# A change to a kernel

A Trainium2 kernel in raw Bass. Each change is traced through the code before it is run; then its result is given, and at the end why.

## The inputs

From the reference program:

~~~python
kernel_name = 'mk_gnn_preln_d2_gnn_r64_96c50f'
~~~

The reference program's inputs, by name, type and shape:

~~~text
x: float32 [50000, 128]
src: int32 [12500]
dst: int32 [12500]
edge_attr_128: float32 [12500, 128]
edge_weight1: float32 [12500, 1]
L0_gnn_W_in: float32 [128, 128]
L0_gnn_b_in: float32 [128]
L0_gnn_Wq: float32 [2, 128, 128]
L0_gnn_bq: float32 [2, 128]
L0_gnn_Wk: float32 [2, 128, 128]
L0_gnn_bk: float32 [2, 128]
L0_gnn_Wv: float32 [2, 128, 128]
L0_gnn_bv: float32 [2, 128]
L0_gnn_We: float32 [2, 1, 128]
L0_gnn_Wskip: float32 [2, 128, 128]
L0_gnn_bskip: float32 [2, 128]
L0_gnn_Wbeta: float32 [2, 384, 1]
L0_gnn_bn_gamma: float32 [2, 128]
L0_gnn_bn_beta: float32 [2, 128]
L1_gnn_u: float32 [64, 128]
L1_gnn_W1a: float32 [256, 256]
L1_gnn_b1a: float32 [256]
L1_gnn_W1b: float32 [256, 128]
L1_gnn_b1b: float32 [128]
L1_gnn_W2a: float32 [384, 256]
L1_gnn_b2a: float32 [256]
L1_gnn_W2b: float32 [256, 128]
L1_gnn_b2b: float32 [128]
~~~

## The kernel

This version passes the check below. Parts that the changes do not touch are left out, as marked.

~~~python
from collections import namedtuple
from contextlib import ExitStack, contextmanager
import concourse.bass as bass
from concourse import mybir
ALU = mybir.AluOpType
ACT = mybir.ActivationFunctionType
F32 = mybir.dt.float32
I32 = mybir.dt.int32
NODES, EDGES, D, HEADS, LAYERS = 50000, 12500, 128, 4, 2
HD = D // HEADS
TILE, TILES = 125, 4
CH = TILE * TILES
NCHUNK, ECHUNK = NODES // CH, EDGES // CH
# ... lines 14 to 21 left out
def made(k):
    return k + AHEAD + 1
# ... lines 24 to 40 left out
def phase(nc, name, also=()):
# ... lines 42 to 50 left out
    with ExitStack() as ctx:
        yield Group(
            sb=lambda n, s, d=F32: ctx.enter_context(nc.sbuf_tensor(f"{name}_{n}", s, d)),
            ps=lambda n, s=(128, 512): ctx.enter_context(nc.psum_tensor(f"{name}_{n}", list(s), F32)),
# ... lines 55 to 62 left out
def hold(sp, seen, sem, value):
    sp.wait_ge(sem, value)
# ... lines 65 to 68 left out
    return table[:, bass.ds(col0, n)]
def pair_rows(table, row0):
    return table[bass.ds(row0, 2 * CH), :].rearrange("(c p j) f -> p c (j f)", c=2, j=TILES)
def pair(buf, q):
    return buf[:, 2 * q:2 * q + 2].rearrange("p c j f -> p c (j f)")
def pair_cols(buf, q):
    return buf[:, 2 * q:2 * q + 2].rearrange("p c e -> p (c e)")
def move_rows(eng, out, in_, sem, n=16):
    eng.dma_start(out[0:SPLIT], in_[0:SPLIT]).then_inc(sem, n)
    eng.dma_start(out[SPLIT:TILE], in_[SPLIT:TILE]).then_inc(sem, n)
def flat(buf, q):
    return buf[:, q].rearrange("p j f -> p (j f)")
def tile_cols(t, j, ordered):
    return t[:, j:CH:TILES] if ordered else t[:, j * TILE:(j + 1) * TILE]
def by_tile(ps):
    return ps[:, 0:CH].rearrange("f (j p) -> f j p", j=TILES)
def in_order(t, ordered):
    return t.rearrange("f (p j) -> f j p", j=TILES) if ordered else t.rearrange("f (j p) -> f j p", j=TILES)
def prepare(nc, a, w, scratch, early):
    with phase(nc, "prep") as ph, nc.Block() as block:
        loaded, ones_made, pool_made = ph.count("loaded"), ph.count("ones_made"), ph.count("pool_made")
        dve_made, pe_made, dst_loaded, flags_made = (ph.count(n) for n in ("dve_made", "pe_made", "dst_loaded", "flags_made"))
        beta3 = ph.sb("beta3", [128, LAYERS, 3])
        wskipT = ph.sb("wskipT", [128, LAYERS, D])
        gate_x = ph.sb("gate_x", [128, LAYERS, D])
        gate_cols = ph.sb("gate_cols", [128, LAYERS, 2])
# ... lines 95 to 101 stand in the diff
        cont, endi, ident_map = early.cont, early.endi, early.ident_map
        ps = ph.ps("small")
        psg = ph.ps("gate")
        n_loads = []
        @block.sync
        def _(sp):
            def load(dst, src):
                sp.dma_start(dst, src).then_inc(loaded, 16)
                n_loads.append(1)
            load(w.W_in[:], a["L0_gnn_W_in"])
            for l in range(LAYERS):
                load(w.Wskip[:, l], a["L0_gnn_Wskip"][l])
            load(w2u[:], a["L1_gnn_W2a"][256:384])
            for l in range(LAYERS):
                load(w.Wq[:, l], a["L0_gnn_Wq"][l])
                load(w.Wk[:, l], a["L0_gnn_Wk"][l])
                load(w.Wv[:, l], a["L0_gnn_Wv"][l])
            load(w.W1a[:], a["L1_gnn_W1a"].rearrange("(b k) m -> k b m", k=128))
            load(w.W1b[:], a["L1_gnn_W1b"].rearrange("(b k) m -> k b m", k=128))
            load(w.W2a[:], a["L1_gnn_W2a"][0:256].rearrange("(b k) m -> k b m", k=128))
            load(w.W2b[:], a["L1_gnn_W2b"].rearrange("(b k) m -> k b m", k=128))
            sp.wait_ge(flags_made, 1)
            sp.dma_start(scratch.ct[0:1, 0:EDGES].rearrange("o (c e) -> (o c) e", e=CH), cont[:, 0:CH]).then_inc(early.flagged, 16)
            sp.dma_start(scratch.ct[0:1, EDGES:EDGES + 1], cont[ECHUNK - 1:ECHUNK, CH:CH + 1]).then_inc(early.flagged, 16)
            sp.wait_ge(pool_made, 2)
            sp.dma_start(scratch.node_map.rearrange("(p n) w -> p (n w)", p=TILE), ident_map[:].rearrange("p n w -> p (n w)")).then_inc(early.written, 16)
# ... lines 128 to 130 left out
        def _(act):
# ... lines 132 to 136 left out
            with nc.allow_non_contiguous_dma(reason="one word a partition"):
# ... lines 138 to 141 left out
                load(w.bskip[:], a["L0_gnn_bskip"].rearrange("l f -> f l"))
# ... lines 143 to 156 left out
        def _(pool):
            pool.memset(win[:], -1).then_inc(pool_made, 1)
            pool.memset(ones[:], 1.0).then_inc(ones_made, 1)
            pool.memset(w.ident[:], 0.0).then_inc(ones_made, 1)
            pool.memset(w.heads[:], 0.0).then_inc(ones_made, 1)
            pool.memset(w.blocks[:], 0.0).then_inc(ones_made, 1)
# ... lines 163 to 166 left out
            pool.affine_select(out=w.ident[:], in_=w.ident[:], compare_op=ALU.not_equal, fill=1.0, base=0,
# ... lines 168 to 170 left out
        def _(dve):
# ... lines 172 to 181 left out
            for h in range(HEADS):
                dve.memset(w.heads[h * HD:(h + 1) * HD, h * HD + 31:h * HD + 32], float(HD) ** -0.5)
                dve.memset(w.blocks[h * HD:(h + 1) * HD, h * HD:(h + 1) * HD], 1.0)
            for l in range(LAYERS):
                after(dve.tensor_tensor(gate_cols[:, l, 0:1], beta3[:, l, 0:1], beta3[:, l, 2:3], ALU.add))
                after(dve.tensor_tensor(gate_cols[:, l, 1:2], beta3[:, l, 1:2], beta3[:, l, 2:3], ALU.subtract))
                after(dve.tensor_scalar(w.gate_out[:, l], ones[:], gate_cols[:, l, 0:1], None, ALU.mult))
                after(dve.tensor_scalar(gate_x[:, l], ones[:], gate_cols[:, l, 1:2], None, ALU.mult))
# ... lines 190 to 192 left out
            after(dve.tensor_copy(w.gate_h[:].rearrange("p l f -> p (l f)"), psg[:, 0:LAYERS * D]))
# ... lines 194 to 201 left out
        def _(pe):
            pe.wait_ge(loaded, all_loaded)
            pe.wait_ge(ones_made, 8)
            for l in range(LAYERS):
                last = pe.transpose(ps[:, l * D:(l + 1) * D], w.Wskip[:, l], w.ident[:])
            last.then_inc(pe_made, 1)
            pe.wait_ge(dve_made, 4 * LAYERS + 1)
            for l in range(LAYERS):
                pe.matmul(psg[:, l * D:(l + 1) * D], wskipT[:, l], gate_x[:, l], start=True, stop=True)
                pe.matmul(psg[:, LAYERS * D + l:LAYERS * D + l + 1], gate_x[:, l], w.bskip[:, l:l + 1], start=True, stop=True)
# ... lines 212 to 225 left out
def norm_relu(act, xn, x, rstd, nb, sem):
    for j in range(x.shape[1]):
        last = act.activation(xn[:, j], x[:, j], ACT.Relu, bias=nb[:, j:j + 1], scale=rstd[:, j:j + 1])
    last.then_inc(sem, 1)
def to_T(pe, ps, rows, ident, sem):
    for j in range(TILES):
        last = pe.transpose(ps[:, j * TILE:(j + 1) * TILE], rows[:, j], ident[0:TILE, 0:TILE])
    last.then_inc(sem, 1)
def to_rows(pe, ps, t, ident, ordered, sem):
    for j in range(TILES):
        last = pe.transpose(ps[0:TILE, j * D:(j + 1) * D], tile_cols(t, j, ordered), ident[:])
    last.then_inc(sem, 1)
def first_layer_in(nc, a, w, scratch, early):
# ... lines 239 to 241 left out
    with phase(nc, "first", (early.written, early.flagged)) as ph:
# ... lines 243 to 250 left out
        h0, sig = ph.sb("h0", [128, 2, CH]), ph.sb("sig", [128, 2, CH])
        h1, y = ph.sb("h1", [128, U, CH]), ph.sb("y", [128, U, CH])
        cont, ywn = ph.sb("cont", [128, 2, CH]), ph.sb("ywn", [128, CH])
        psT, psW, psX, psZ = ([ph.ps(f"{n}{s}") for s in range(2)] for n in ("psT", "psW", "psX", "psZ"))
# ... lines 255 to 258 left out
        names = "stats seen aggr rstd nb xn xT h0 w_in h1 xz sig y ystats ywn"
# ... lines 260 to 276 left out
        with nc.Block() as block:
            @block.sync
            def _(sp):
# ... lines 280 to 313 left out
                steps(chunks, [(-6, load_index), (0, load), (3, store_x), (9, load_flags), (15, store_h), (18, store_y)])
# ... lines 315 to 322 left out
            def _(pool):
# ... lines 324 to 337 left out
                steps(chunks, [(0, fetch)])
            @block.vector
            def _(dve):
# ... lines 341 to 372 left out
                def make_h1(k):
# ... lines 374 to 377 left out
                    if q != SRC:
                        dve.wait_ge(m.xz, kept(k, U))
                    dve.wait_ge(h1_stored[q], 16 * (k // U) + 16)
                    dve.tensor_scalar(h1[:, q], psW[k % 2][:, 0:CH], w.b_in[:, 0:1], 0.0, ALU.add, ALU.max).then_inc(h1_sem(q), 1)
                def make_y(k):
# ... lines 383 to 385 left out
                    dve.wait_ge(m.sig, kept(k))
                    dve.wait_ge(m.ystats, kept(k, U))
                    dve.wait_ge(y_stored[q], 16 * (k // U) + 16)
                    dve.scalar_tensor_tensor(out=y[:, q], in0=psX[k % 2][:, 0:CH], scalar=w.bskip[:, 0:1],
                                             in1=sig[:, k % 2], op0=ALU.add, op1=ALU.mult).then_inc(m.y, 1)
                def ystats(k):
# ... lines 392 to 394 left out
                    if q < DST:
                        dve.wait_ge(m.y, kept(k))
                        i = 4 * r + q
                        dve.bn_stats(w.ystats[:, i * 6:i * 6 + 6], y[:, q]).then_inc(m.ystats, 1)
# ... lines 399 to 401 left out
                    dve.wait_ge(m.ystats, kept(k, 1))
                    dve.scalar_tensor_tensor(out=ywn[:], in0=cont[:, r % 2], scalar=-1.0, in1=y[:, q], op0=ALU.add, op1=ALU.mult).then_inc(m.ywn, 1)
                    dve.wait_ge(m.ywn, made(r))
                    dve.bn_stats(w.wends[:, r * 6:r * 6 + 6], ywn[:]).then_inc(m.ystats, 1)
                steps(chunks, [(14, make_h1), (2, stats), (17, make_y), (2, aggr), (18, ystats), (3, inverse_root)])
            @block.tensor
            def _(pe):
                def turn(k):
                    pe.wait_ge(m.xn, made(k))
                    pe.wait_ge(m.h0, made(k - 2))
                    to_T(pe, psT[k % 2], xn[:, k % 2], w.ident, m.xT)
# ... lines 413 to 416 left out
                def skip(k):
# ... lines 418 to 422 left out
                    pe.matmul(psZ[k % 2][:, 0:CH], w.gate_h[:, 0], h1[:, q], start=True, stop=True)
                    pe.matmul(psX[k % 2][:, 0:CH], w.Wskip[:, 0], h1[:, q], start=True, stop=True).then_inc(m.xz, 1)
                steps(chunks, [(11, turn), (13, first), (15, skip)])
            @block.scalar
            def _(act):
                def make_xn(k):
                    act.wait_ge(m.nb, made(k // U))
                    act.wait_ge(m.xT, made(k - 2))
                    q, s = k % U, k // U % 2
                    norm_relu(act, xn[:, k % 2], x[:, k % X], rstd[:, s, q * TILES:(q + 1) * TILES], nb[:, s, q * TILES:(q + 1) * TILES], m.xn)
                def make_h0(k):
                    act.wait_ge(m.xT, made(k))
                    act.wait_ge(m.w_in, made(k - 2))
                    if k % U < DST:
                        act.activation(h0[:, k % 2], psT[k % 2][:, 0:CH], ACT.Identity).then_inc(m.h0, 1)
                    else:
                        act.activation(by_edge(h0[:, k % 2]), by_tile(psT[k % 2]), ACT.Identity).then_inc(m.h0, 1)
                def make_h1(k):
# ... lines 441 to 444 left out
                    act.wait_ge(m.xz, kept(k, U))
                    act.wait_ge(h1_stored[q], 16 * (k // U) + 16)
                    act.activation(h1[:, q], psW[k % 2][:, 0:CH], ACT.Relu, bias=w.b_in[:, 0:1]).then_inc(h1_sem(q), 1)
                def make_sig(k):
                    if k % U == SRC:
                        return
                    act.wait_ge(m.xz, kept(k))
                    act.wait_ge(m.y, kept(k, 2))
                    act.activation(sig[:, k % 2], psZ[k % 2][:, 0:CH], ACT.Sigmoid, bias=w.gate_b[:, 0:1]).then_inc(m.sig, 1)
                steps(chunks, [(12, make_h0), (14, make_h1), (10, make_xn), (16, make_sig)])
def batch_norm_params(nc, w, l):
    with phase(nc, f"bn{l}") as ph, nc.Block() as block:
# ... lines 457 to 463 left out
        def _(dve):
# ... lines 465 to 470 left out
            after(dve.bn_aggr(agg[:, 0], w.ystats[:]))
# ... lines 472 to 475 left out
            after(dve.tensor_tensor(tmp[:, 0:1], agg[:, 1, 0:1], agg[:, 2, 0:1], ALU.subtract))
            after(dve.scalar_tensor_tensor(out=tmp[:, 1:2], in0=tmp[:, 0:1], scalar=ratio, in1=agg[:, 0, 0:1], op0=ALU.mult, op1=ALU.add))
            after(dve.tensor_tensor(tmp[:, 2:3], sq[:, 2:3], sq[:, 1:2], ALU.subtract))
            after(dve.scalar_tensor_tensor(out=tmp[:, 3:4], in0=tmp[:, 2:3], scalar=ratio, in1=sq[:, 0:1], op0=ALU.mult, op1=ALU.add))
            after(dve.tensor_tensor(tmp[:, 4:5], tmp[:, 1:2], tmp[:, 1:2], ALU.mult))
            after(dve.tensor_tensor(tmp[:, 5:6], tmp[:, 3:4], tmp[:, 4:5], ALU.subtract))
# ... lines 482 to 486 left out
            after(dve.tensor_tensor(w.bn[:, 1:2], w.beta[:, l:l + 1], tmp[:, 6:7], ALU.subtract))
# ... lines 488 to 491 left out
def dense_second(nc, a, w, scratch):
    U = 8
    with phase(nc, "second") as ph:
# ... lines 495 to 499 left out
        sig = ph.sb("sig", [128, 2, CH])
        y = ph.sb("y", [128, U, CH])
        psR = [ph.ps(f"psR{s}") for s in range(2)]
        psX = [ph.ps(f"psX{s}") for s in range(2)]
        psZ = [ph.ps(f"psZ{s}") for s in range(2)]
# ... lines 505 to 509 left out
        m = Group(**{n: ph.stage(n + "_made") for n in "si row bn h2 turned rows xz sig y ystats".split()})
        with nc.Block() as block:
# ... lines 512 to 536 left out
            def _(act):
                def bn(k, q, r):
                    act.wait_ge(y_loaded[q // 2], 16 * r + 16)
                    act.wait_ge(m.h2, made(k - 2))
                    act.activation(act1[:, q % 2], yin[:, q], ACT.Relu, bias=w.bn[:, 1:2], scale=w.bn[:, 0:1]).then_inc(m.bn, 1)
# ... lines 542 to 546 left out
                def make_sig(k, q, r):
                    act.wait_ge(m.xz, made(k))
                    act.wait_ge(m.y, made(k - 2))
                    act.activation(sig[:, q % 2], psZ[q % 2][:, 0:CH], ACT.Sigmoid, bias=w.gate_b[:, 1:2]).then_inc(m.sig, 1)
# ... lines 551 to 561 left out
            def _(dve):
# ... lines 563 to 568 left out
                def make_h2(k, q, r):
                    dve.wait_ge(m.bn, made(k))
                    dve.wait_ge(h_loaded[q // 2], 16 * r + 16)
                    dve.wait_ge(m.xz, made(k - U))
                    dve.tensor_tensor(h2[:, q], act1[:, q % 2], hin[:, q], ALU.add).then_inc(m.h2, 1)
                def make_y(k, q, r):
                    dve.wait_ge(m.sig, made(k))
                    dve.wait_ge(m.ystats, made(k - U))
                    dve.wait_ge(y_stored[q // 2], 16 * r + 16)
                    dve.scalar_tensor_tensor(out=y[:, q], in0=psX[q % 2][:, 0:CH], scalar=w.bskip[:, 1:2],
                                             in1=sig[:, q % 2], op0=ALU.add, op1=ALU.mult).then_inc(m.y, 1)
                def ystats(k, q, r):
                    dve.wait_ge(m.y, made(k))
                    dve.bn_stats(w.ystats[:, bass.ds(k * 6, 6)], y[:, q]).then_inc(m.ystats, 1)
                dve.wait_ge(src_loaded, 16)
                pipeline(dve, NCHUNK, U, [(0, take_index), (3, take_row), (1, make_h2), (4, make_y), (5, ystats)])
            @block.tensor
            def _(pe):
                def turn(k, q, r):
                    pe.wait_ge(m.rows, made(k - 2))
                    to_rows(pe, psR[q % 2], h2[:, q], w.ident, False, m.turned)
                def skip(k, q, r):
                    pe.wait_ge(m.h2, made(k))
                    pe.wait_ge(m.y, made(k - 2))
                    pe.matmul(psZ[q % 2][:, 0:CH], w.gate_h[:, 1], h2[:, q], start=True, stop=True)
                    pe.matmul(psX[q % 2][:, 0:CH], w.Wskip[:, 1], h2[:, q], start=True, stop=True).then_inc(m.xz, 1)
                pipeline(pe, NCHUNK, U, [(2, skip), (2, turn)])
def dense_last(nc, a, w, scratch, out):
    U = 8
    with phase(nc, "last") as ph:
# ... lines 599 to 620 left out
        names = "bn xh turned x1 x1b stats seen aggr eps rstd nb xn xT g hidden hid0 hid1 o_ps o"
# ... lines 622 to 632 left out
        with nc.Block() as block:
# ... lines 634 to 667 left out
            def _(act):
                def bn(k, q, r):
                    act.wait_ge(y_loaded[q // 2], 16 * r + 16)
                    act.wait_ge(m.turned, made(k - 2))
                    act.activation(act1[:, q % 2], yin[:, q], ACT.Relu, bias=w.bn[:, 1:2], scale=w.bn[:, 0:1]).then_inc(m.bn, 1)
                def make_xn(k, q, r):
                    act.wait_ge(m.nb, made(k))
                    act.wait_ge(m.xT, made(k - 2))
                    norm_relu(act, xn[:, q % 2], x1[:, q], rstd[:, q % 4], nb[:, q % 4], m.xn)
                def make_g(k, q, r):
                    act.wait_ge(m.xT, made(k))
                    act.wait_ge(m.hidden, made(k - 2))
                    act.activation(g[:, q % 2], psT[:, 0:CH], ACT.Identity).then_inc(m.g, 1)
# ... lines 681 to 684 left out
                def edges_bn(c, s, r):
                    act.wait_ge(e_loaded[s], 48 * r + 48)
                    act.wait_ge(e.h3, made(c - 2))
                    act.activation(eact[:, s], eyn[:, s], ACT.Relu, bias=w.bn[:, 1:2], scale=w.bn_neg[:]).then_inc(e.bn, 1)
# ... lines 689 to 747 left out
            def _(pe):
                def turn(k, q, r):
                    pe.wait_ge(m.bn, made(k))
                    pe.wait_ge(m.x1, made(k - 2))
                    to_rows(pe, psR[q % 2], act1[:, q % 2], w.ident, False, m.turned)
                def turn_back(k, q, r):
                    pe.wait_ge(m.xn, made(k))
                    pe.wait_ge(m.g, made(k - 1))
                    to_T(pe, psT, xn[:, q % 2], w.ident, m.xT)
# ... lines 757 to 772 left out
                def turn_edges(c, s, r):
                    pe.wait_ge(e.h3, made(c))
                    pe.wait_ge(e.rows, made(c - 1))
                    to_rows(pe, psE, eh3[:, s], w.ident, True, e.turned)
# ... lines 777 to 791 left out
def steps(n, stages):
    for t in range(min(0, min(lag for lag, _ in stages)), n + max(lag for lag, _ in stages)):
        for lag, stage in stages:
            if 0 <= t - lag < n:
                stage(t - lag)
def compact_flags(scratch):
    t = scratch.ct[0:1, 0:CH + 1]
    return bass.AP(t.tensor, t.offset, [[CH, ECHUNK], [1, CH + 1]])
def run_row(table, col0):
    return table[0:1, bass.ds(col0, CH)].to_broadcast([128, CH])
def cont_window(scratch, col0):
    return scratch.ct[0:1, col0:col0 + CH + 1].to_broadcast([128, CH + 1])
def attention(nc, a, w, scratch, l):
    U, C = 4, ECHUNK
    with phase(nc, f"att{l}") as ph:
        hd, hs = ph.sb("hd", [128, C, CH]), ph.sb("hs", [128, C, CH])
        ew = ph.sb("ew", [1, U, CH])
        qs, prod = ph.sb("qs", [128, 2, CH]), ph.sb("prod", [128, 2, CH])
        sel = ph.sb("sel", [128, C, 128])
        ind = ph.sb("ind", [128, 32])
        cont = ph.sb("cont", [128, CH + 1])
        apart = ph.sb("apart", [128, CH + 1])
        hflag, tflag, hmask, tmask = (ph.sb(n, [128, CH]) for n in ("hflag", "tflag", "hmask", "tmask"))
        fwd, bwd, run, ex, wt = (ph.sb(n, [128, CH]) for n in ("fwd", "bwd", "run", "ex", "wt"))
        tr, near, through, near_mask, through_mask, zmax, zsum = (
            ph.sb(n, [128, 2, 32]) for n in ("tr", "near", "through", "near_mask", "through_mask", "zmax", "zsum"))
        run_cont = ph.sb("run_cont", [128, U, CH + 1])
# ... lines 819 to 824 stand in the diff
        psX, psZ = [bank[4], bank[6]], [bank[5], bank[7]]
        in_loaded, ew_loaded, cont_loaded = (ph.loaded(n, U) for n in ("in_loaded", "ew_loaded", "cont_loaded"))
        win_loaded, made_first = ph.count("win_loaded"), ph.count("made_first")
        idx = ph.sb("idx", [TILE, U, TILES], I32)
        idx_loaded, moved = ph.loaded("idx_loaded", U), ph.loaded("moved", U)
        if l == 0:
            er = ph.sb("er", [TILE, C, TILES, MAPW], I32)
# ... lines 832 to 838 stand in the diff
        loads = 32 if l == 0 else 16
        LAST = C - 1
        with nc.Block() as block:
            @block.sync
            def _(sp):
                ph.start(sp)
                sp.wait_ge(made_first, 1)
                for h in range(HEADS):
                    sp.dma_start(cont[32 * h:32 * h + C], compact_flags(scratch)).then_inc(win_loaded, 16)
                def load_index(k):
                    q = k % U
                    hold(sp, ph.seen, m.xT if l else m.scattered, made(k - U))
                    sp.dma_start(idx[:, q], index_slot(scratch.src_row if l else scratch.end_index, k * CH)).then_inc(idx_loaded[q], 16)
                def load(k):
                    q = k % U
                    if k >= U:
                        hold(sp, ph.seen, in_loaded[q], loads * (k // U))
                    sp.dma_start(hd[:, k], cols_of(scratch.hdT, k * CH)).then_inc(in_loaded[q], 16)
                    if l == 0:
                        sp.dma_start(hs[:, k], cols_of(scratch.hsT, k * CH)).then_inc(in_loaded[q], 16)
                def load_weight(i):
                    k, q = i % C, i % U
                    if i >= U:
                        hold(sp, ph.seen, m.qk if i - U < C else m.v, made((i - U) % C))
                    sp.dma_start(ew[:, q], a["edge_weight1"][k * CH:(k + 1) * CH, :].rearrange("e o -> o e")).then_inc(ew_loaded[q], 16)
                def load_cont(k):
                    q = k % U
                    hold(sp, ph.seen, m.yn, made(k - U))
                    sp.dma_start(run_cont[:, q], cont_window(scratch, k * CH)).then_inc(cont_loaded[q], 16)
                def store(k):
                    q = k % U
                    hold(sp, ph.seen, m.yn, made(k))
                    sp.dma_start(cols_of(scratch.ydT, k * CH), yn[:, q]).then_inc(yn_stored[q], 16)
                steps(C, [(0, load_index), (0, load), (0, load_weight)])
                if l == 1:
                    sp.wait_ge(counted, 1)
                    sp.dma_start(scratch.rcnt.rearrange("o (c e) -> (o c) e", e=CH), bwd[0:C]).then_inc(rcnt_stored, 16)
                steps(C, [(0, lambda k: load_weight(C + k)), (0, load_cont), (4, store)])
                for q in range(U):
                    sp.wait_ge(yn_stored[q], 16 + 16 * len(range(q, C, U)))
                    sp.wait_ge(moved[q], 16 * TILES * len(range(q, C, U)))
            @block.tensor
            def _(pe):
                def turn(k):
                    pe.wait_ge(moved[k % U], 16 * TILES * (k // U + 1))
                    pe.wait_ge(m.hs, made(k - 1))
                    to_T(pe, psT, rows[:, k % U], w.ident, m.xT)
                def query_key(k):
                    s = k % 2
                    pe.wait_ge(in_loaded[k % U], loads * (k // U + 1))
                    pe.wait_ge(ew_loaded[k % U], 16 * (k // U + 1))
                    if l == 1:
                        pe.wait_ge(m.hs, made(k))
                    pe.wait_ge(m.qs, made(k - 2))
                    pe.wait_ge(m.prod, made(k - 2))
                    pe.matmul(psQ[s][:, 0:CH], w.Wq[:, l], hd[:, k], start=True, stop=True)
                    pe.matmul(psK[s][:, 0:CH], w.Wk[:, l], hs[:, k], start=True, stop=False)
                    pe.matmul(psK[s][:, 0:CH], w.We[:, l], ew[:, k % U], start=False, stop=True).then_inc(m.qk, 1)
                def score(k):
                    pe.wait_ge(m.prod, made(k))
                    pe.matmul(psS[:, 0:CH], w.heads[:, 31 - k:159 - k], prod[:, k % 2], start=(k == 0), stop=(k == LAST)).then_inc(m.score, 1)
                def value(k):
                    i = C + k
                    if k < 2:
                        pe.wait_ge(m.prod, made(LAST))
                    pe.wait_ge(ew_loaded[i % U], 16 * (i // U + 1))
                    pe.wait_ge(m.vs, made(k - 2))
                    pe.matmul(psV[k % 2][:, 0:CH], w.Wv[:, l], hs[:, k], start=True, stop=False)
                    pe.matmul(psV[k % 2][:, 0:CH], w.We[:, l], ew[:, i % U], start=False, stop=True).then_inc(m.v, 1)
                def spread(k):
                    pe.wait_ge(m.weight, made(0))
                    pe.wait_ge(m.pv, made(k - 2))
# ... lines 911 to 922 stand in the diff
            def _(pool):
                pool.memset(cont[:], 0.0).then_inc(made_first, 1)
                if l == 0:
                    pool.iota(er[:], [[CH, C], [1, TILES], [0, MAPW]], base=NODES, channel_multiplier=TILES).then_inc(made_first, 1)
                    pool.wait_ge(made_first, 2)
                def fetch(k):
                    q = k % U
                    pool.wait_ge(idx_loaded[q], 16 * (k // U) + 16)
                    pool.wait_ge(m.xT, made(k - U))
                    gather(pool, ph.seen, rows[:, q], scratch.h2, idx[:, q], moved[q])
                def scatter(k):
                    q = k % U
                    pool.wait_ge(idx_loaded[q], 16 * (k // U) + 16)
                    scatter_ends(pool, ph.seen, scratch.node_map, er[:, k], idx[:, q], moved[q])
                def scattered(k):
# ... lines 938 to 943 stand in the diff
                    act.wait_ge(m.xT, made(k))
                    act.activation(by_edge(hs[:, k]), by_tile(psT), ACT.Identity).then_inc(m.hs, 1)
                def query(k):
                    act.wait_ge(m.qk, made(k))
                    act.wait_ge(m.prod, made(k - 2))
                    act.activation(qs[:, k % 2], psQ[k % 2][:, 0:CH], ACT.Identity, bias=w.bq[:, l:l + 1]).then_inc(m.qs, 1)
                def value(k):
# ... lines 951 to 956 stand in the diff
                    act.activation(sig[:, k % 2], psZ[k % 2][:, 0:CH], ACT.Sigmoid, bias=w.gate_b[:, l:l + 1]).then_inc(m.sig, 1)
# ... lines 958 to 964 stand in the diff
                def after(ins):
                    nonlocal n
                    n += 1
                    ins.then_inc(compact, 1)
                    dve.wait_ge(compact, n)
                def product(k):
                    s = k % 2
                    dve.wait_ge(m.qs, made(k))
                    dve.wait_ge(m.score, made(k - 2))
                    dve.scalar_tensor_tensor(out=prod[:, s], in0=psK[s][:, 0:CH], scalar=w.bk[:, l:l + 1], in1=qs[:, s],
                                             op0=ALU.add, op1=ALU.mult).then_inc(m.prod, 1)
                def across(values, z, keep, op):
                    after(dve.transpose(tr[:, 0], values[:, 0:32]))
                    after(dve.transpose(tr[:, 1], values[:, CH - 32:CH]))
                    after(dve.tensor_tensor(tr[:], tr[:], near_mask[:] if op == ALU.max else near[:], ALU.add if op == ALU.max else ALU.mult))
                    first, none = (ALU.add, -BIG) if op == ALU.max else (ALU.mult, 0.0)
                    after(dve.tensor_tensor_scan(z[:, 0, 30::-1], keep[:, 0, 31:0:-1], tr[:, 0, 31:0:-1], none, first, op))
                    after(dve.tensor_tensor_scan(z[:, 1, 1:32], keep[:, 1, 0:31], tr[:, 1, 0:31], none, first, op))
                    after(dve.transpose(tr[:, 0], z[:, 0]))
                    after(dve.transpose(tr[:, 1], z[:, 1]))
                    return tr[:, 1, 31:32], tr[:, 0, 0:1]
                dve.wait_ge(win_loaded, 16 * HEADS)
                dve.tensor_scalar(apart[:], cont[:], -1.0, BIG, ALU.add, ALU.mult)
                dve.memset(hflag[:, 0:1], 1.0)
                dve.memset(tflag[:, CH - 1:CH], 1.0)
                after(dve.tensor_tensor_scan(hflag[:, 1:CH], cont[:, 1:CH], cont[:, 1:CH], 1.0, ALU.mult, ALU.mult))
# ... lines 991 to 1004 left out
                after(dve.tensor_tensor(ind[:], w.ident[:, 0:32], w.ident[:, 32:64], ALU.add))
                after(dve.tensor_tensor(ind[:], ind[:], w.ident[:, 64:96], ALU.add))
                after(dve.tensor_tensor(ind[:], ind[:], w.ident[:, 96:128], ALU.add))
                after(dve.tensor_tensor(sel[:], w.blocks[:].rearrange("p (o m) -> p o m", o=1).to_broadcast([128, C, 128]),
                                        ind[:, 0:C].rearrange("p (c o) -> p c o", o=1).to_broadcast([128, C, 128]), ALU.mult))
                if l == 1:
                    after(dve.memset(ex[:], 1.0))
                    after(dve.tensor_tensor_scan(fwd[:], cont[:, 0:CH], ex[:], 0.0, ALU.mult, ALU.add))
                    before, _ = across(fwd, zsum, through, ALU.add)
                    after(dve.scalar_tensor_tensor(out=run[:], in0=hflag[:], scalar=before, in1=fwd[:], op0=ALU.mult, op1=ALU.add))
                    dve.reciprocal(bwd[:], run[:]).then_inc(counted, 1)
                steps(C, [(0, product)])
                score = psS[:, 0:CH]
                dve.wait_ge(m.score, made(LAST))
                if l == 1:
                    dve.wait_ge(rcnt_stored, 16)
                after(dve.tensor_tensor_scan(fwd[:], apart[:, 0:CH], score, -BIG, ALU.add, ALU.max))
                after(dve.tensor_tensor_scan(bwd[:, ::-1], apart[:, CH:0:-1], psS[:, CH - 1::-1], -BIG, ALU.add, ALU.max))
                after(dve.tensor_tensor(run[:], fwd[:], bwd[:], ALU.max))
                before, behind = across(run, zmax, through_mask, ALU.max)
                after(dve.scalar_tensor_tensor(out=run[:], in0=hmask[:], scalar=before, in1=run[:], op0=ALU.add, op1=ALU.max))
                after(dve.scalar_tensor_tensor(out=run[:], in0=tmask[:], scalar=behind, in1=run[:], op0=ALU.add, op1=ALU.max))
                dve.tensor_tensor(run[:], score, run[:], ALU.subtract).then_inc(shifted, 1)
                dve.wait_ge(exps_made, 1)
                after(dve.tensor_tensor_scan(fwd[:], cont[:, 0:CH], ex[:], 0.0, ALU.mult, ALU.add))
                after(dve.tensor_tensor_scan(bwd[:, ::-1], cont[:, CH:0:-1], ex[:, ::-1], 0.0, ALU.mult, ALU.add))
                after(dve.tensor_tensor(fwd[:], fwd[:], ex[:], ALU.subtract))
                after(dve.tensor_tensor(run[:], fwd[:], bwd[:], ALU.add))
                before, behind = across(run, zsum, through, ALU.add)
                after(dve.scalar_tensor_tensor(out=run[:], in0=hflag[:], scalar=before, in1=run[:], op0=ALU.mult, op1=ALU.add))
                after(dve.scalar_tensor_tensor(out=run[:], in0=tflag[:], scalar=behind, in1=run[:], op0=ALU.mult, op1=ALU.add))
                after(dve.reciprocal(bwd[:], run[:]))
                dve.tensor_tensor(wt[:], ex[:], bwd[:], ALU.mult).then_inc(m.weight, 1)
                def weigh(k):
                    s = k % 2
                    dve.wait_ge(m.spread, made(k))
                    dve.wait_ge(m.vs, made(k))
                    dve.tensor_tensor(pv[:, s], psB[s][:, 0:CH], vs[:, s], ALU.mult).then_inc(m.pv, 1)
# ... lines 1043 to 1071 stand in the diff
        yn, hd, yw = (ph.sb(n, [128, U, CH]) for n in ("yn", "hd", "yw"))
        xd = ph.sb("xd", [TILE, U, TILES, D]) if l else None
        cont = ph.sb("cont", [128, U, CH])
        yb, act1, actw, sig, yw2, ywn = (ph.sb(n, [128, 2, CH]) for n in ("yb", "act1", "actw", "sig", "yw2", "ywn"))
        hn, hw = ph.sb("hn", [128, U, CH]), ph.sb("hw", [128, U, CH])
        rows = ph.sb("rows", [TILE, U, TILES, D])
        psR = [ph.ps(f"psR{s}") for s in range(2)]
        psX = [ph.ps(f"psX{s}") for s in range(2)]
        psZ = [ph.ps(f"psZ{s}") for s in range(2)]
        in_loaded = ph.loaded("in_loaded", U)
        hn_stored, rows_stored = ph.stored("hn_stored", U), ph.stored("rows_stored", U)
        names = "yb bn hn turned rows bnw hw xz sig yw2 ywn ywstats init"
        m = Group(**{n: ph.stage(n + "_made") for n in names.split()})
        table = scratch.h2 if l == 0 else scratch.x1
        last_of_slot = m.hw if l == 0 else m.rows
        col = lambda k: (ECHUNK - 1) * CH - k * CH
        with nc.Block() as block:
            @block.sync
            def _(sp):
                ph.start(sp)
                def load(k, q, r):
                    hold(sp, ph.seen, last_of_slot, made(k - U))
                    hold(sp, ph.seen, m.hn, made(k - U))
                    hold(sp, ph.seen, m.ywn, made(k - U))
                    sp.dma_start(yn[:, q], cols_of(scratch.ydT, col(k))).then_inc(in_loaded[q], 16)
                    sp.dma_start(hd[:, q], cols_of(scratch.hdT, col(k))).then_inc(in_loaded[q], 16)
# ... lines 1098 to 1112 left out
            def _(dve):
                dve.memset(yb[:, 1, 0:1], 0.0).then_inc(m.init, 1)
                dve.wait_ge(m.init, made(0))
                def spread(k, q, r):
# ... lines 1117 to 1119 left out
                    dve.tensor_tensor_scan(yb[:, q % 2, ::-1], cont[:, q, ::-1], yn[:, q, ::-1], yb[:, 1 - q % 2, 0:1],
                                           ALU.mult, ALU.subtract).then_inc(m.yb, 1)
                def make_h(k, q, r):
# ... lines 1123 to 1125 left out
                    dve.tensor_tensor(hn[:, q], act1[:, q % 2], hd[:, q], ALU.add).then_inc(m.hn, 1)
                    if l == 0:
                        dve.wait_ge(m.bnw, made(k))
                        dve.wait_ge(m.xz, made(k - U))
                        dve.tensor_tensor(hw[:, q], actw[:, q % 2], hd[:, q], ALU.add).then_inc(m.hw, 1)
# ... lines 1131 to 1134 left out
                def make_y(k, q, r):
                    dve.wait_ge(m.sig, made(k))
                    dve.scalar_tensor_tensor(out=yw2[:, q % 2], in0=psX[q % 2][:, 0:CH], scalar=w.bskip[:, 1:2],
                                             in1=sig[:, q % 2], op0=ALU.add, op1=ALU.mult).then_inc(m.yw2, 1)
# ... lines 1139 to 1142 left out
                pipeline(dve, ECHUNK, U, [(0, spread), (2, make_h), (5, make_y) if l == 0 else (4, make_rows)])
            @block.scalar
            def _(act):
                def bn(k, q, r):
                    act.wait_ge(m.yb, made(k))
                    act.wait_ge(m.hn, made(k - 2))
                    act.activation(act1[:, q % 2], yb[:, q % 2], ACT.Relu, bias=w.bn[:, 1:2], scale=w.bn[:, 0:1]).then_inc(m.bn, 1)
                    if l == 0:
                        act.wait_ge(m.hw, made(k - 2))
                        act.activation(actw[:, q % 2], yw[:, q], ACT.Relu, bias=w.bn[:, 1:2], scale=w.bn[:, 0:1]).then_inc(m.bnw, 1)
                def make_sig(k, q, r):
                    act.wait_ge(m.xz, made(k))
                    act.wait_ge(m.yw2, made(k - 2))
                    act.activation(sig[:, q % 2], psZ[q % 2][:, 0:CH], ACT.Sigmoid, bias=w.gate_b[:, 1:2]).then_inc(m.sig, 1)
# ... lines 1157 to 1161 left out
            def _(pe):
                def turn(k, q, r):
                    pe.wait_ge(m.hn, made(k))
                    pe.wait_ge(m.rows, made(k - 2))
                    to_rows(pe, psR[q % 2], hn[:, q], w.ident, True, m.turned)
                    if l == 0:
                        pe.wait_ge(m.hw, made(k))
                        pe.wait_ge(m.yw2, made(k - 2))
                        pe.matmul(psZ[q % 2][:, 0:CH], w.gate_h[:, 1], hw[:, q], start=True, stop=True)
                        pe.matmul(psX[q % 2][:, 0:CH], w.Wskip[:, 1], hw[:, q], start=True, stop=True).then_inc(m.xz, 1)
                pipeline(pe, ECHUNK, U, [(3, turn)])
def edge_last(nc, a, w, scratch, out):
    U = 4
    N2 = 2 * TILES
    with phase(nc, "elast") as ph:
# ... lines 1177 to 1199 left out
        names = ("xb stats aggr_seen aggr sd rstd nb xn xT g eaT eT hid0 hid1 hidden psm msg tot mean "
# ... lines 1201 to 1203 left out
        with nc.Block() as block:
# ... lines 1205 to 1239 left out
            def _(dve):
# ... lines 1241 to 1265 left out
                def total(k, q, r):
# ... lines 1267 to 1284 left out
                pipeline(dve, ECHUNK, U, [(2, bias), (0, stats), (0, aggr), (6, output), (3, add_bias), (4, total), (5, half2), (3, half)], peel=U)
            @block.tensor
            def _(pe):
                def turn(k, q, r):
                    pe.wait_ge(m.xn, made(k))
                    pe.wait_ge(m.eT, made(k - 1))
                    for j in range(TILES):
                        for s in range(2):
                            last = pe.transpose(psT[s][:, j * TILE:(j + 1) * TILE], xn[:, q % 2, s * TILES + j], w.ident[0:TILE, 0:TILE])
                    last.then_inc(m.xT, 1)
# ... lines 1295 to 1309 left out
                def turn_attr(k, q, r):
                    pe.wait_ge(ea_loaded[q], 16 * r + 16)
                    pe.wait_ge(m.g, made(k))
                    for j in range(TILES):
                        last = pe.transpose(psT[0][:, j * TILE:(j + 1) * TILE], ea[:, q, j], w.ident[0:TILE, 0:TILE])
# ... lines 1315 to 1333 left out
            def _(act):
# ... lines 1335 to 1338 left out
                def make_xn(k, q, r):
                    act.wait_ge(m.nb, made(k))
                    act.wait_ge(m.xT, made(k - 2))
                    norm_relu(act, xn[:, q % 2], x[:, q], rstd[:, q], nb[:, q], m.xn)
                def make_g(k, q, r):
                    act.wait_ge(m.xT, made(k))
                    act.wait_ge(m.hidden2, made(k - U))
                    act.activation(by_edge(g[:, q, 0]), by_tile(psT[0]), ACT.Identity)
                    act.activation(by_edge(g[:, q, 1]), by_tile(psT[1]), ACT.Identity).then_inc(m.g, 1)
                def make_msg(k, q, r):
                    act.wait_ge(m.psm, made(k))
                    act.wait_ge(m.tot, made(k - 2))
                    act.activation(msg[:, q % 2], psM[:, 0:CH], ACT.Identity, bias=w.b1b[:, 0:1]).then_inc(m.msg, 1)
                def make_eT(k, q, r):
                    act.wait_ge(m.eaT, made(k))
                    act.wait_ge(m.hidden, made(k - 2))
                    act.activation(by_edge(eT[:, q % 2]), by_tile(psT[0]), ACT.Identity).then_inc(m.eT, 1)
                def half(k, q, r):
                    act.wait_ge(m.hidden, made(k))
                    act.wait_ge(m.psm, made(k - 2))
                    act.activation(hid[:, q % 2, 0], psH[0][:, 0:CH], ACT.Relu, bias=w.b1a[:, 0:1]).then_inc(m.hid0, 1)
                def half2(k, q, r):
                    act.wait_ge(m.hidden2, made(k))
                    act.wait_ge(m.o_ps, made(k - 2))
                    act.activation(hid2[:, q % 2, 0], psG[0][:, 0:CH], ACT.Relu, bias=w.b2u[:, 0:1]).then_inc(m.hid20, 1)
                pipeline(act, ECHUNK, U, [(3, make_g), (2, make_xn), (4, make_msg), (3, make_eT), (5, half2), (3, half), (1, deviation)])
def program(nc, a, out):
    dram = lambda n, s, d=F32: nc.dram_tensor(n, s, d, kind="Internal").ap()
    scratch = Group(
        ct=dram("ct", (1, EDGES + 1)), rcnt=dram("rcnt", (1, EDGES)), end_index=dram("end_index", (EDGES,), I32),
        node_map=dram("node_map", (NODES, MAPW), I32),
        src_row=dram("src_row", (EDGES,), I32),
        hT=dram("hT", (128, NODES)), yT=dram("yT", (128, NODES)),
        h2=dram("h2_rows", (NODES + EDGES, D)), x1=dram("x1_rows", (NODES + EDGES, D)),
        xd=dram("xd_rows", (EDGES, D)), x1d=dram("x1d_rows", (EDGES, D)),
        hdT=dram("hdT", (128, EDGES)), hsT=dram("hsT", (128, EDGES)), ydT=dram("ydT", (128, EDGES)),
        ywT=dram("ywT", (128, EDGES)))
    with ExitStack() as ctx:
        sb = lambda n, s, d=F32: ctx.enter_context(nc.sbuf_tensor(n, s, d))
        L = LAYERS
# ... lines 1379 to 1385 stand in the diff
            gate_b=sb("gate_b", [128, L]), gate_bh=sb("gate_bh", [128, L]), b1a=sb("b1a", [128, 2]),
            b1b=sb("b1b", [128, 1]), b2u=sb("b2u", [128, 2]), b2b=sb("b2b", [TILE, D]),
            power=sb("power", [128, 2 * TILES]), eps=sb("eps", [128, 2 * TILES]), two=sb("two", [128, 1]),
            ystats=sb("ystats", [128, 6 * NCHUNK]), ends=sb("ends", [128, 6 * ECHUNK]), wends=sb("wends", [128, 6 * ECHUNK]),
            bn=sb("bn", [128, 2]), bn_neg=sb("bn_neg", [128, 1]))
        with ExitStack() as opening:
            kept = lambda n, s, d=I32: opening.enter_context(nc.sbuf_tensor(n, s, d))
            early = Group(cont=kept("flags", [ECHUNK, CH + 1], F32), endi=kept("endi", [ECHUNK, CH]),
                          ident_map=kept("ident_map", [TILE, NODES // TILE, MAPW]),
                          written=nc.alloc_semaphore("maps_written"), flagged=nc.alloc_semaphore("flags_written"))
            prepare(nc, a, w, scratch, early)
            first_layer_in(nc, a, w, scratch, early)
        attention(nc, a, w, scratch, 0)
        batch_norm_params(nc, w, 0)
        edge_update(nc, a, w, scratch, 0)
        dense_second(nc, a, w, scratch)
        attention(nc, a, w, scratch, 1)
        batch_norm_params(nc, w, 1)
        dense_last(nc, a, w, scratch, out)
        edge_last(nc, a, w, scratch, out)
_INS = ['x', 'src', 'dst', 'edge_attr_128', 'edge_weight1', 'L0_gnn_W_in', 'L0_gnn_b_in', 'L0_gnn_Wq', 'L0_gnn_bq',
        'L0_gnn_Wk', 'L0_gnn_bk', 'L0_gnn_Wv', 'L0_gnn_bv', 'L0_gnn_We', 'L0_gnn_Wskip', 'L0_gnn_bskip',
        'L0_gnn_Wbeta', 'L0_gnn_bn_gamma', 'L0_gnn_bn_beta', 'L1_gnn_u', 'L1_gnn_W1a', 'L1_gnn_b1a', 'L1_gnn_W1b',
        'L1_gnn_b1b', 'L1_gnn_W2a', 'L1_gnn_b2a', 'L1_gnn_W2b', 'L1_gnn_b2b']
def kernel(**inputs):
    import numpy as _np
# ... lines 1412 to 1423 left out
~~~

## The check

Each version is built for the chip and then run in the instruction-level simulator with its race detector on. The run must end, and the outputs must be finite and agree with the reference within bounds. A version can fail by a data race, a semaphore race, a deadlock, NaN or inf, wrong values, a read of memory that it has not written, or a refusal by the build. The simulator fills memory that was never written with NaN and refuses most reads of bytes that still belong to an earlier tile.

## Change 1, to the kernel above

~~~diff
--- before.py
+++ after.py
@@ -95,7 +95,7 @@
         ucol = ph.sb("ucol", [128, 1])
         b2a = ph.sb("b2a", [128, 2])
         w2u = ph.sb("w2u", [128, 256])
-        ones = ph.sb("ones", [128, D])
+        ones = w.ones
         win = ph.sb("win", [ECHUNK, CH + 2], I32)
         apart = ph.sb("apart", [ECHUNK, CH])
         lifted = ph.sb("lifted", [ECHUNK, CH])
@@ -819,6 +819,7 @@
         vs, pv = qs, prod
         o, sig, dx = (ph.sb(n, [128, 2, CH]) for n in ("o", "sig", "dx"))
         yn = ph.sb("yn", [128, U, CH])
+        hdg, u = (fwd, run), (bwd, ex)
         bank = [ph.ps(f"bank{i}") for i in range(8)]
         psQ, psK, psS, psT = bank[0:2], bank[2:4], bank[4], bank[5]
         psV, psB = bank[0:2], bank[2:4]
@@ -832,7 +833,7 @@
         else:
             rows = ph.sb("rows", [TILE, U, TILES, D])
         yn_stored = ph.stored("yn_stored", U)
-        names = "scattered xT hs qk qs prod score weight spread v vs pv o xz gated sig dx gx y yn ystats"
+        names = "scattered xT hs qk qs prod score weight spread v vs pv o xz gated hdg u sig dx gx y yn ystats"
         m = Group(**{n: ph.stage(n + "_made") for n in names.split()})
         compact, shifted, exps_made = (ph.count(n) for n in ("compact_step", "shifted", "exps_made"))
         counted, rcnt_stored = ph.count("counted"), ph.count("rcnt_stored")
@@ -911,12 +912,13 @@
                     pe.matmul(psB[k % 2][:, 0:CH], sel[:, k], wt[:], start=True, stop=True).then_inc(m.spread, 1)
                 def skip(k):
                     pe.wait_ge(m.dx, made(k - 2))
+                    if k < 2:
+                        pe.wait_ge(m.weight, made(0))
+                    pe.matmul(psX[k % 2][:, 0:CH], w.Wskip[:, l], hd[:, k], start=True, stop=True).then_inc(m.xz, 1)
+                def gate(k):
+                    pe.wait_ge(m.u, made(k))
                     pe.wait_ge(m.sig, made(k - 2))
-                    pe.matmul(psX[k % 2][:, 0:CH], w.Wskip[:, l], hd[:, k], start=True, stop=True)
-                    pe.matmul(psZ[k % 2][:, 0:CH], w.gate_h[:, l], hd[:, k], start=True, stop=False).then_inc(m.xz, 1)
-                def gate(k):
-                    pe.wait_ge(m.o, made(k))
-                    pe.matmul(psZ[k % 2][:, 0:CH], w.gate_out[:, l], o[:, k % 2], start=False, stop=True).then_inc(m.gated, 1)
+                    pe.matmul(psZ[k % 2][:, 0:CH], w.ones[:], u[k % 2][:], start=True, stop=True).then_inc(m.gated, 1)
                 steps(C, [(0, turn)] * l + [(l, query_key), (l + 1, score)])
                 steps(C, [(0, value), (0, spread), (1, skip), (1, gate)])
             @block.gpsimd
@@ -938,6 +940,14 @@
                     pool.wait_ge(moved[k % U], 16 * TILES * (k // U + 1))
                     pool.sem_inc(m.scattered, 1)
                 steps(C, [(0, fetch)] if l else [(0, scatter), (1, scattered)])
+                def mix(k):
+                    s = k % 2
+                    pool.wait_ge(m.sig, made(k))
+                    pool.wait_ge(m.dx, made(k))
+                    pool.tensor_tensor(dx[:, s], sig[:, s], dx[:, s], ALU.mult).then_inc(m.gx, 1)
+                    pool.wait_ge(m.gx, made(k))
+                    pool.tensor_tensor(dx[:, s], dx[:, s], o[:, s], ALU.add).then_inc(m.y, 1)
+                steps(C, [(0, mix)])
             @block.scalar
             def _(act):
                 def source(k):
@@ -951,6 +961,10 @@
                     act.wait_ge(m.v, made(k))
                     act.wait_ge(m.pv, made(k - 2))
                     act.activation(vs[:, k % 2], psV[k % 2][:, 0:CH], ACT.Identity, bias=w.bv[:, l:l + 1]).then_inc(m.vs, 1)
+                def gate_part(k):
+                    act.wait_ge(m.weight, made(0))
+                    act.wait_ge(m.u, made(k - 2))
+                    act.activation(hdg[k % 2][:], hd[:, k], ACT.Identity, scale=w.gate_h[:, l, 0:1]).then_inc(m.hdg, 1)
                 def gate(k):
                     act.wait_ge(m.gated, made(k))
                     act.wait_ge(m.gx, made(k - 2))
@@ -958,7 +972,7 @@
                 steps(C, [(0, source)] * l + [(l, query)])
                 act.wait_ge(shifted, 1)
                 act.activation(ex[:], run[:], ACT.Exp).then_inc(exps_made, 1)
-                steps(C, [(0, value), (1, gate)])
+                steps(C, [(0, gate_part), (0, value), (1, gate)])
             @block.vector
             def _(dve):
                 n = 0
@@ -1043,29 +1057,34 @@
                 def total(k):
                     s, q = k % 2, k % U
                     dve.wait_ge(cont_loaded[q], 16 * (k // U + 1))
-                    dve.wait_ge(m.gated, made(k - 2))
+                    dve.wait_ge(m.y, made(k - 2))
                     dve.wait_ge(m.pv, made(k))
                     dve.wait_ge(m.o, made(k - 1))
                     dve.tensor_tensor_scan(o[:, s], run_cont[:, q, 0:CH], pv[:, s], o[:, 1 - s, CH - 1:CH] if k else 0.0,
                                            ALU.mult, ALU.add).then_inc(m.o, 1)
+                def gate_input(k):
+                    s = k % 2
+                    dve.wait_ge(m.o, made(k))
+                    dve.wait_ge(m.hdg, made(k))
+                    dve.wait_ge(m.gated, made(k - 2))
+                    dve.scalar_tensor_tensor(out=u[s][:], in0=o[:, s], scalar=w.gate_out[:, l, 0:1], in1=hdg[s][:],
+                                             op0=ALU.mult, op1=ALU.add).then_inc(m.u, 1)
+                def difference(k):
+                    s = k % 2
+                    dve.wait_ge(m.xz, made(k))
+                    dve.wait_ge(m.o, made(k))
+                    dve.wait_ge(m.yn, made(k - 2))
+                    dve.scalar_tensor_tensor(out=dx[:, s], in0=psX[s][:, 0:CH], scalar=w.bskip[:, l:l + 1], in1=o[:, s],
+                                             op0=ALU.add, op1=ALU.subtract).then_inc(m.dx, 1)
                 def combine(k):
                     s, q = k % 2, k % U
-                    dve.wait_ge(m.xz, made(k))
-                    dve.wait_ge(m.o, made(k))
-                    dve.scalar_tensor_tensor(out=dx[:, s], in0=psX[s][:, 0:CH], scalar=w.bskip[:, l:l + 1], in1=o[:, s],
-                                             op0=ALU.add, op1=ALU.subtract).then_inc(m.dx, 1)
-                    dve.wait_ge(m.sig, made(k))
-                    dve.wait_ge(m.dx, made(k))
-                    dve.tensor_tensor(dx[:, s], sig[:, s], dx[:, s], ALU.mult).then_inc(m.gx, 1)
-                    dve.wait_ge(m.gx, made(k))
-                    dve.tensor_tensor(dx[:, s], dx[:, s], o[:, s], ALU.add).then_inc(m.y, 1)
                     dve.wait_ge(m.y, made(k))
                     dve.wait_ge(yn_stored[q], 16 * (k // U) + 16)
                     dve.wait_ge(m.ystats, made(k - U))
                     dve.scalar_tensor_tensor(out=yn[:, q], in0=run_cont[:, q, 1:CH + 1], scalar=-1.0, in1=dx[:, s], op0=ALU.add, op1=ALU.mult).then_inc(m.yn, 1)
                     dve.wait_ge(m.yn, made(k))
                     dve.bn_stats(w.ends[:, k * 6:k * 6 + 6], yn[:, q]).then_inc(m.ystats, 1)
-                steps(C, [(0, weigh), (0, total), (1, combine)])
+                steps(C, [(2, combine), (0, weigh), (0, total), (0, gate_input), (0, difference)])
 def edge_update(nc, a, w, scratch, l):
     U = 8
     with phase(nc, f"upd{l}") as ph:
@@ -1379,7 +1398,7 @@
         w = Group(
             W_in=sb("W_in", [128, D]), Wq=sb("Wq", [128, L, D]), Wk=sb("Wk", [128, L, D]), Wv=sb("Wv", [128, L, D]),
             Wskip=sb("Wskip", [128, L, D]), We=sb("We", [1, L, D]), gate_h=sb("gate_h", [128, L, D]),
-            gate_out=sb("gate_out", [128, L, D]), heads=sb("heads", [128, D + 32]), blocks=sb("blocks", [128, D]), ident=sb("ident", [128, 128]),
+            gate_out=sb("gate_out", [128, L, D]), heads=sb("heads", [128, D + 32]), blocks=sb("blocks", [128, D]), ones=sb("ones", [128, D]), ident=sb("ident", [128, 128]),
             W1a=sb("W1a", [128, 2, 256]), W1b=sb("W1b", [128, 2, D]), W2a=sb("W2a", [128, 2, 256]),
             W2b=sb("W2b", [128, 2, D]), b_in=sb("b_in", [128, 1]), bq=sb("bq", [128, L]), bk=sb("bk", [128, L]),
             bv=sb("bv", [128, L]), bskip=sb("bskip", [128, L]), gamma=sb("gamma", [128, L]), beta=sb("beta", [128, L]),
~~~

### Trace

1. The hunks in order:
- `prepare`: `ones` becomes an alias of `w.ones`.
- Attention buffers: `hdg = (fwd, run)` and `u = (bwd, ex)`, four existing [128, 500] fp32 tensors.
- `names`: stages `hdg` and `u` are added.
- PE: `skip` writes only psX. `gate` becomes one closed matmul of `w.ones` and `u` into psZ.
- Pool: `mix` makes gx and y in place in `dx`.
- ACT: `gate_part` writes `hdg`, at lag 0.
- DVE: `combine` splits into `difference` and `combine` (lag 2), and `gate_input` is new. `total` waits on `m.y`.
- `program`: `ones` [128, 128] joins `w`.

2. Is the arithmetic the same? `w.gate_out[:, l]` is `ones` times `gate_cols[:, l, 0:1]`, so its 128 columns are equal. `gate_h` copies `wskipT[:, l]` against `gate_x[:, l]`, whose columns are equal too, so column 0 stands for all of them. The old psZ was gate_h.T @ hd + gate_out.T @ o. The new one is ones.T @ (gate_h0*hd + gate_out0*o). Both give the same sum on every output partition, differing only in fp32 rounding. Lines 190 to 192 are left out and the printed copy is taken as it stands.

3. Who writes `w.ones`? `pool.memset(ones[:], 1.0).then_inc(ones_made, 1)` in `prepare` now hits the persistent tensor. No printed line changes it later, and attention follows in later blocks. As stationary operand it is [128, 128] fp32, the shape of the old `gate_out`.

4. Space in attention, bytes per partition, l = 1: hd+hs 100000, ew 8000, qs+prod 8000, sel 12800, ind 128, cont+apart 4008, four flag tensors 8000, five of 2000 make 10000, seven of 256 make 1792, run_cont 8016, o+sig+dx 12000, yn 8000, idx 64, rows 8192. The sum is 181000 + 8000 = 189000. For `w`: W_in 512, Wq/Wk/Wv 3072, Wskip/We/gate_h/gate_out 4096, heads 640, blocks+ones+ident 1536, W1a..W2b 6144, b2b 512, ystats 2400, ends+wends 1200, which is 20112, plus about 200 of small columns (about 600 if each is padded to 32). The total is near 209300, or about 210000 padded, against about 208 KiB, so it fits. The other phases grow by 512 too; the totals of `first`, `last` and `elast` cannot be formed.

5. Are `fwd` and `run` free when ACT writes `hdg`? `gate_part` waits `m.weight, made(0)`, incremented by `dve.tensor_tensor(wt[:], ex[:], bwd[:], ALU.mult)`. Every earlier read of `fwd` and `run` is either under `after`, with its wait, or is ACT's own Exp, which DVE waited for through `exps_made`. The write is ordered after them all.

6. Are `bwd` and `ex` free when DVE writes `u`? The `wt` instruction reads both. u(0) waits `m.hdg, made(0)`, whose producer waited on weight, so the `wt` read has completed. In layer 1 the DMA that reads `bwd` is covered by `dve.wait_ge(rcnt_stored, 16)`, long before. Closed.

7. Rotation of the two-slot pairs. hdg(k) waits u(k-2), its only reader. u(k) waits gated(k-2), the PE reader. For k = 12 slot 0 is `fwd`/`bwd`, last used at k = 10, and both waits name 10. At k = 24 they name 22.

8. ACT reads `hd[:, k]` with no wait of its own on `in_loaded`. PE waited `in_loaded[k % U]` in `query_key` for each k of 0 to 24, and m.qk leads to qs, to prod, to `m.score, made(LAST)`, then to weight. The chain of completions covers all 25 loads.

9. PSUM. psX[0] is bank 4, which is psS. The last reader of psS is the subtract that increments `shifted`, and ex, hence weight, follows it. skip(0) and skip(1) wait on weight. psZ[0] is bank 5, psT in layer 1; its ACT readers finish before hs and score. gate(k) waits u(k), which comes after weight. Reuse: skip(k) waits dx(k-2), the DVE read of psX; gate(k) waits sig(k-2), the ACT read of psZ. With start and stop in one matmul no open accumulation group remains. No two engines meet in a bank.

10. `o`: total(k) overwrites o[s]. The readers of o(k-2) are total(k-1), closed by `m.o, made(k-1)`; gate_input(k-2), closed because y(k-2) needs sig, which needs gated, which needs u; difference(k-2), closed because y needs dx; and Pool's add, which is y itself. The wait on `m.y, made(k-2)` covers the last three.

11. `dx` and `sig`: difference(k) waits `m.yn, made(k - 2)`, the read by combine(k-2). y(k-2) precedes that yn, so Pool is done. sig(k) waits gx(k-2), Pool's only read of `sig`. The Trainium skill's GPSIMD page warns that consecutive Pool instructions are not a barrier between cores; `pool.wait_ge(m.gx, made(k))` stands between the two. All Pool operands are SBUF, so the PSUM ban is not touched.

12. `pv`: weigh(k) overwrites the slot read by total(k-2). total(k-1) waited `m.o, made(k-2)` earlier on the same DVE queue, so the read has completed.

13. Can the queues lock? DVE trip k: combine(k-2), weigh(k), total(k), gate_input(k), difference(k). difference(0) needs xz(0), issued by PE at t = 1 after value(1) and spread(1). Of vs and pv these need only early counts, because k-2 is negative. At k = 1, DVE waits xz(1) at PE t = 2, behind gate(0), value(2) and spread(2): u(0) is made, vs(0) comes from ACT t = 0, pv(0) is made. At k = 12, xz(12) sits behind gate(11) with u(11) made and sig(9), value(13) with vs(11), and spread(13) with pv(11). ACT reaches vs(11) in t = 11, after gate_part(11) with u(9) and gate(9) with gx(7). None needs dx(12).

14. combine(10) at t = 12 waits y(10), which needs sig(10). ACT gate(10) runs at t = 11 behind value(11), which needs v(11) and pv(9). PE gate(10) at t = 11 needs u(10) and sig(8). All were issued before DVE trip 12. At the tail t = 25 and 26 give combine(23) and combine(24). ACT and PE gate(24) run at t = 25, after u(24). It ends.

15. SP: value(k+1) on PE needs weight load C+k+1, which follows load_cont(k), and store(k-4), both holding yn(k-4). combine(k-4) ran at DVE t = k-2, so SP is free. load_cont(k) waits yn(k-4), after both readers of that `run_cont` slot, since yn needs y and y needs o.

16. Pool queue: `mix` stands after all fetches or scatters. The increments of m.gx and m.y for each chunk now come from one engine each, Pool, in trip order. The body of `stage` is left out; the two new stages are used as the others are.

17. Operand legality: ACT's `scale=w.gate_h[:, l, 0:1]` is [128, 1]; the skill allows a pointer scale. DVE's `gate_input` takes two SBUF tensors starting at partition 0, so no quadrants differ. `difference` has one PSUM input.

18. Nothing fails in the printed lines. The riskiest new access is the reuse of `bwd`/`ex` and `fwd`/`run`, closed by `act.wait_ge(m.weight, made(0))` with `dve.wait_ge(m.hdg, made(k))`. What remains is the unseen space totals of other phases. The forecast is that the version passes.

Verdict before the run: it passes the check (chance of passing: 90 in 100).

### Result

The version passed the check. It also gave the right result on a Trainium2 chip.

## Why change 1 passed

A near version deadlocked:

~~~text
DeadlockException: Deadlock detected!
simulate(): machine quiescent with 8 timeline(s) still parked — deadlock:
  Core 0: DVE waits for an instruction of its own.
  The program has branches, so an instruction said to be still to come may never run.
  Core 0: DVE is stuck at I-12357 (TensorScalarPtr, kernel.py:1077): att0_yn_made (Sem150) is 16 and must be >= 17. DVE I-12361 (TensorScalarPtr, kernel.py:1084) would add 1, but comes 2 instructions after this wait, on the same engine; 24 more instructions would add to it.
[cut]
~~~

From that version to this one:

~~~diff
--- before.py
+++ after.py
@@ -1085,5 +1085,5 @@
                     dve.wait_ge(m.yn, made(k))
                     dve.bn_stats(w.ends[:, k * 6:k * 6 + 6], yn[:, q]).then_inc(m.ystats, 1)
-                steps(C, [(0, weigh), (0, total), (0, gate_input), (0, difference), (2, combine)])
+                steps(C, [(2, combine), (0, weigh), (0, total), (0, gate_input), (0, difference)])
 def edge_update(nc, a, w, scratch, l):
     U = 8
~~~

The place most easily broken is the vector queue's order. `difference(k)` waits `m.yn, made(k - 2)` before it overwrites the `dx` slot that `combine(k - 2)` reads, and both run on the same engine. With `combine` at lag 2, both fall in trip k. The passing line `steps(C, [(2, combine), (0, weigh), (0, total), (0, gate_input), (0, difference)])` puts the increment first.

The near version has `(2, combine)` last. In trip 2, `difference(2)` waits for `made(0)`, and `combine(0)` stands behind it. The message shows this: `att0_yn_made` is 16 and must be >= 17, and I-12361, on the same engine 2 instructions later, would add 1. Its count of 24 more fits the 25 `combine` calls. The other parked timelines are likely a consequence.

Moving `combine` to the front does not create another cycle. `combine(k - 2)` needs `y`, hence `sig`, `gated` and `u` of chunk k-2, and vector work for that chunk was issued in trip k-2. The tensor and scalar engines issue their `gate(k - 2)` in trip k-1, needing nothing from vector trip k.

The deciding rule comes from the code and the message: a wait cannot be met by an instruction behind it in the same in-order queue.

The trace in hindsight. The forecast was right. Steps 13 and 14 decided it: they list the vector trip with combine(k-2) first and show that y(10) is reachable before trip 12. Step 11 names the wait on `m.yn, made(k - 2)`, but no step says that this wait is met only because combine precedes difference in the trip. Step 18 ranks the buffer reuse as riskiest instead. Step 5 is false in its list of readers: `run` is also read by the subtract that increments `shifted` and, in layer 1, by the reciprocal that increments `counted`, neither under `after`. Its conclusion holds, because the Exp waits on `shifted`, and the vector engine waits on `rcnt_stored`, whose DMA follows `counted`. Step 4 is false where it says that the other phases grow by 512: `prepare` gives up its own `ones` of 512 bytes, so it does not grow. The other steps hold. The 189000 and 20112 byte sums recount correctly. Step 2 rested on left-out lines for `gate_h`, step 16 on the unseen body of `stage`, and step 4 left other phases' totals open. The passing build settles the space doubt, and the right result on the chip supports the `gate_h` reading.

To carry over. When a stage is split and its parts are given different lags on one in-order engine, check for each wait on that engine's own later stage that the incrementing call comes in an earlier trip or earlier in the same trip's list, starting with the first trip in which the wait exceeds the initial count.
